# Decoder layer: self-attention, windowed rotary cross-attention, routed and shared feed-forward

A Trainium2 kernel in Tile, and a series of changes to it. Each change is traced through the code, then its result is given.

The kernel software-pipelines 64 attention sequences, 32 self and 32 cross: trip `n` runs `maxima` for one sequence, `mix` for the one two before, `turn_maxima` and `weights` for the one before, then `project` for the one three before. Preparation of later pairs and of expert chunks is cut into pieces that `spread` files in `plan` under slot `3 * n + k`, and `fill(k)` issues them. Scores use a four-bank PSUM tile, replaced after `scores.close()` by the `ps_r` tiles of the expert blocks, and everything else cycles through four one-bank tiles, while SBUF tags with a fixed number of slots hold normalised inputs, projections and rows. Routed rows are scattered to `rows_in` in DRAM, read back in 39 blocks of 128 rows, run through one expert each and scattered to `out`. `tc.manual_schedule` keeps the listed engines in written order, and tracked reads and writes of tiles supply the waits between engines.

## The inputs

The reference program's inputs, by name, type and shape:

~~~text
x: float32 [32, 128, 128]
ctx_1024: float32 [32, 128, 128]
L0_attn_w_in: float32 [384, 128]
L0_attn_b_in: float32 [384]
L0_attn_w_out: float32 [128, 128]
L0_attn_b_out: float32 [128]
L0_xattn_wq: float32 [1024, 128]
L0_xattn_wk: float32 [1024, 128]
L0_xattn_wv: float32 [1024, 128]
L0_xattn_wo: float32 [128, 1024]
L0_ffn_up: float32 [8, 256, 128]
L0_ffn_gate: float32 [8, 256, 128]
L0_ffn_down: float32 [8, 128, 256]
L0_ffn_router: float32 [8, 128]
L0_ffn_w_up_s: float32 [256, 128]
L0_ffn_w_gate_s: float32 [256, 128]
L0_ffn_w_down_s: float32 [128, 256]
~~~

## The kernel

This version passes the check below.

~~~python
from contextlib import ExitStack
import concourse.bass as bass
import concourse.tile as tile
from concourse import mybir
from concourse._compat import with_exitstack
from concourse.masks import make_identity
F32 = mybir.dt.float32
BF16 = mybir.dt.bfloat16
I32 = mybir.dt.int32
AF = mybir.ActivationFunctionType
ALU = mybir.AluOpType
AX = mybir.AxisListType
PSUM = bass.MemoryType.PSUM
P = 128
B = 32
T = 128
D = 128
NH = 16
NG = 4
HD1 = 8
HD2 = 64
VW = 16
E2 = NH * HD2
WINDOW = 32
NE = 8
FF = 256
CB = 4
NCH = B // CB
CT = CB * T
HB = 2
HT = HB * T
MASK_POOL = (0, 2)
MASK_DVE = (1, 3)
LEAD = 8
FILLS = 2
EPS = 1e-5
NEG = -1e30
ROW = 2 * D + 1
NBLK = B * T // P + NE - 1
ROWS = NE * B * T + (NBLK + 1) * P
@with_exitstack
def decoder_kernel(
    ctx: ExitStack,
    tc: tile.TileContext,
    x: bass.AP,
    ctxT: bass.AP,
    wq1: bass.AP,
    wk1: bass.AP,
    wv1: bass.AP,
    bqk1: bass.AP,
    bv1: bass.AP,
    wo1: bass.AP,
    bo1: bass.AP,
    wq2: bass.AP,
    wk2: bass.AP,
    wv2: bass.AP,
    wo2: bass.AP,
    rope: bass.AP,
    select: bass.AP,
    up: bass.AP,
    down: bass.AP,
    shared_e: bass.AP,
    router: bass.AP,
    out: bass.AP,
):
    nc = tc.nc
    out_rows = out.rearrange("b t d -> (b t) d")
    const = ctx.enter_context(tc.tile_pool(name="const", bufs=1))
    big = ctx.enter_context(tc.tile_pool(name="big", bufs=2))
    work = ctx.enter_context(tc.tile_pool(name="work", bufs=2))
    small = ctx.enter_context(tc.tile_pool(name="small", bufs=4))
    ps_b = ctx.enter_context(tc.tile_pool(name="ps_b", bufs=4, space=PSUM))
    dram = ctx.enter_context(tc.tile_pool(name="dram", bufs=1, space=bass.MemoryType.DRAM))
    scores = ctx.enter_context(ExitStack())
    ps_q = scores.enter_context(tc.tile_pool(name="ps_q", bufs=1, space=PSUM))
    E = mybir.EngineType
    ctx.enter_context(tc.manual_schedule(engines={E.PE, E.DVE, E.Activation, E.SP, E.Pool}))
    def bank(name):
        return ps_b.tile([P, 512], F32, tag="bank", name=name)
    def quad(name):
        return ps_q.tile([P, NG, 512], F32, tag="quad", name=name)
    def follow(this, name, reason):
        tc.add_manual_dep(
            this.ins, name,
            mybir.DependencyInfo(mybir.DependencyClass.Sync, mybir.DependencyReason.DATA),
            reason=reason,
        )
    x_all = const.tile([P, B, D], F32, name="x_all")
    def load(src, shape, name, eng):
        t = const.tile(shape, F32, name=name)
        eng.dma_start(out=t, in_=src)
        return t
    def load_x(c):
        bs = slice(c * CB, (c + 1) * CB)
        nc.sync.dma_start(out=x_all[:, bs, :], in_=x[bs].rearrange("b t d -> t b d"))
    for h in range(CB // HB):
        bs = slice(h * HB, (h + 1) * HB)
        nc.sync.dma_start(out=x_all[:, bs, :], in_=x[bs].rearrange("b t d -> t b d"))
    wq1_sb = load(wq1, [P, P], "wq1_sb", nc.scalar)
    wk1_sb = load(wk1, [P, P], "wk1_sb", nc.scalar)
    bqk1_sb = load(bqk1, [P, 2], "bqk1_sb", nc.scalar)
    sel_sb = load(select, [P, 2, NG], "sel_sb", nc.scalar)
    wv1_sb = load(wv1, [P, D], "wv1_sb", nc.sync)
    wo1_sb = load(wo1, [P, D], "wo1_sb", nc.sync)
    bv1_sb = load(bv1, [P, 1], "bv1_sb", nc.sync)
    bo1_sb = load(bo1.partition_broadcast(P), [P, D], "bo1_sb", nc.sync)
    load_x(1)
    rope_sb = load(rope, [P, 2, 3, T], "rope_sb", nc.sync)
    wk2_sb = load(wk2, [P, NG, 2, P], "wk2_sb", nc.sync)
    wq2_sb = load(wq2, [P, NG, 2, P], "wq2_sb", nc.sync)
    wv2_sb = load(wv2, [P, E2], "wv2_sb", nc.sync)
    wo2_sb = load(wo2, [P, E2 // P, D], "wo2_sb", nc.sync)
    for c in range(2, NCH):
        load_x(c)
    router_sb = load(router, [P, NE], "router_sb", nc.sync)
    s_all = load(shared_e, [P, 2 * FF + FF // P * D], "shared_sb", nc.sync)
    s_up = s_all[:, : 2 * FF].rearrange("p (w f) -> p w f", w=2)
    s_down = s_all[:, 2 * FF :].rearrange("p (f d) -> p f d", f=FF // P)
    mhalf = const.tile([P, CB], F32, name="mhalf")
    nc.gpsimd.memset(mhalf, -0.5)
    ident = const.tile([P, P], F32, name="ident")
    make_identity(nc, ident)
    ident_h = const.tile([P, P], BF16, name="ident_h")
    maxima = [const.tile([P, NG, 32], BF16, name=f"max{n}") for n in range(2)]
    for t in maxima:
        nc.gpsimd.memset(t, 0.0)
    parts = const.tile([P, NG, P], BF16, name="parts")
    ones_pad = const.tile([P, NG, 32], F32, name="ones_pad")
    arena = const.tile([P, 6 * 1024], F32, name="arena")
    m1 = [
        arena[:, n * 2048 : (n + 1) * 2048].rearrange("p (w j t) -> p w j t", w=2, j=NG)
        for n in range(2)
    ]
    v1 = [
        arena[:, (4 + n) * 1024 : (5 + n) * 1024].rearrange("p (i d) -> p i d", i=HB)
        for n in range(2)
    ]
    w_up = arena[:, : 4 * 1024].rearrange("p (e u f) -> p e u f", e=NE, u=2)
    w_down = arena[:, 4 * 1024 :].rearrange("p (e f d) -> p e f d", e=NE, f=FF // P)
    mask = const.tile([P, NG, T], BF16, name="mask")
    mask_t = const.tile([P, NG, T], BF16, name="mask_t")
    ones = const.tile([P, P], BF16, name="ones")
    rank = const.tile([P, NE], F32, name="rank")
    earlier = const.tile([P, P], BF16, name="earlier")
    first_row = const.tile([P, NE], F32, name="first_row")
    place = const.tile([P, B], I32, name="place")
    token = const.tile([P, B + 1], I32, name="token")
    seen = const.tile([P, NE], BF16, name="seen")
    number_of = const.tile([P, 1], F32, name="number_of")
    sums = [const.tile([P, 2 * NE], F32, name=f"sums{n}") for n in range(4)]
    blank = work.tile([P, 2, ROW], F32, tag="row", name="blank", bufs=4)
    bo_sb = const.tile([P, D], F32, name="bo_sb")
    bv_rep = const.tile([P, P], F32, name="bv_rep")
    for t in v1:
        nc.gpsimd.memset(t[:, :, : (NH + 1) * VW], 1.0)
    nc.gpsimd.memset(ones_pad, 0.0)
    for j in range(NG):
        nc.gpsimd.memset(ones_pad[:, j, j * HD1 : (j + 1) * HD1], 1.0)
    def output_bias():
        pb = bank("pb")
        nc.tensor.matmul(pb[:, :D], bv_rep, wo1_sb, start=True, stop=True)
        nc.vector.tensor_tensor(bo_sb, pb[:, :D], bo1_sb, ALU.add)
    def constants_mask(n):
        m, sign = ((mask, 1), (mask_t, -1))[n]
        pattern = [[32, NG], [-1, T]]
        part = m[:32]
        nc.gpsimd.memset(part, 0.0)
        for base, s in ((0, sign), (WINDOW, -sign)):
            nc.gpsimd.affine_select(
                out=part, in_=part, compare_op=ALU.is_ge, fill=NEG, base=base,
                pattern=[[step * s, size] for step, size in pattern], channel_multiplier=s,
            )
        for r in range(1, NG):
            nc.sync.dma_start(out=m[32 * r : 32 * r + 32], in_=part)
    def constants_routing():
        nc.gpsimd.memset(ones, 1.0)
        for t, pattern, base in ((rank, [[-1, NE]], NE), (first_row, [[B * T, NE]], 0)):
            nc.gpsimd.iota(t, pattern=pattern, base=base, channel_multiplier=0,
                           allow_small_or_imprecise_dtypes=True)
        nc.gpsimd.memset(seen, 0.0)
        nc.gpsimd.memset(earlier, 1.0)
        nc.gpsimd.affine_select(
            out=earlier, in_=earlier, compare_op=ALU.is_gt, fill=0.0,
            base=0, pattern=[[1, P]], channel_multiplier=-1,
        )
        nc.gpsimd.iota(number_of, pattern=[[0, 1]], base=0, channel_multiplier=1,
                       allow_small_or_imprecise_dtypes=True)
        for t in sums:
            nc.gpsimd.memset(t[:, :NE], 0.0)
        nc.gpsimd.iota(token, pattern=[[T, B + 1]], base=0, channel_multiplier=1)
    def constants_blank():
        nc.gpsimd.memset(blank, 0.0)
        nc.vector.tensor_copy(
            blank[:, :, 2 * D :].bitcast(I32).rearrange("p r o -> p (r o)"),
            token[:, B :].to_broadcast([P, 2]),
        )
    rows_in = dram.tile([ROWS, ROW], F32, name="rows_in")
    blanks = list(range(0, ROWS, 2 * P))
    def fill_rows(behind):
        for _ in range(min(FILLS, len(blanks))):
            r0 = blanks.pop(0)
            write = nc.sync.dma_start(
                out=rows_in[r0 : r0 + 2 * P].rearrange("(p r) d -> p r d", p=P), in_=blank
            )
            follow(write, behind.ins.name, "in parts")
    mvs = {}
    def stats(kind, b):
        st = small.tile([P, 6], F32, tag="stats", name=f"stats_{kind}{b}")
        nc.vector.bn_stats(out=st, in_=x_all[:, b, :])
        if (kind, b // 2) not in mvs:
            mvs[kind, b // 2] = small.tile(
                [P, 2, 2], F32, tag=f"mv_{kind}", name=f"mv_{kind}{b // 2}", bufs=8
            )
        nc.vector.bn_aggr(out=mvs[kind, b // 2][:, b % 2, :], in_=st)
    def normed(kind, bs, xn, eng=None):
        for n in range(0, len(bs), 2):
            name, size = f"{kind}{bs[n]}", min(2, len(bs) - n)
            mv = mvs[kind, bs[n] // 2][:, bs[n] % 2 :, :]
            rstd = small.tile([P, 2], F32, tag="rstd", name=f"rstd_{name}")
            nc.gpsimd.tensor_scalar(
                rstd[:, :size], mv[:, :size, 1:2].rearrange("p b o -> p (b o)"), EPS, None, ALU.add
            )
            nc.gpsimd.tensor_tensor(rstd[:, :size], rstd[:, :size], mhalf[:, :size], ALU.pow)
            for i in range(size):
                (eng or nc.gpsimd).tensor_scalar(
                    xn[:, n + i, :], x_all[:, bs[n + i], :], mv[:, i, 0:1], rstd[:, i : i + 1],
                    ALU.subtract, ALU.mult,
                )
    def turned(kind, bs, xn):
        name = f"{kind}{bs[0]}"
        pt = bank(f"pxn_{name}")
        for i in range(len(bs)):
            nc.tensor.transpose(pt[:, i * T : (i + 1) * T], xn[i // 2][:, i % 2, :D], ident)
        xnT = work.tile([P, len(bs) * T], F32, tag=f"xnT_{kind}", name=f"xnT_{name}")
        nc.scalar.copy(xnT, pt[:, : len(bs) * T])
        return xnT
    def prep_self(h):
        name = f"s{h}"
        st = {"v": v1[h % 2], "bs": [h * HB + i for i in range(HB)]}
        bs = st["bs"]
        def norm():
            st["xn"] = work.tile([P, HB, D], F32, tag="xn", name=f"xn_{name}")
            for b in bs:
                stats("s", b)
            normed("s", bs, st["xn"], nc.vector if h < 2 else None)
        def turn():
            st["xnT"] = turned("s", bs, [st["xn"]])
        def keep():
            xs = x_all[:, bs[0] : bs[0] + HB, :]
            nc.gpsimd.tensor_tensor(xs, xs, st["xn"], ALU.add)
            nc.gpsimd.tensor_tensor(
                xs, xs, bo_sb[:, None, :].to_broadcast([P, HB, D]), ALU.add
            )
        def project():
            if h == 0:
                nc.vector.tensor_scalar(
                    bqk1_sb[:, 0:1], bqk1_sb[:, 0:1], HD1**-0.5, None, ALU.mult
                )
            pp = bank(f"pqk_{name}")
            for which, w in ((1, wk1_sb), (0, wq1_sb)):
                nc.tensor.matmul(
                    pp[:, which * HT : (which + 1) * HT], w, st["xnT"], start=True, stop=True
                )
            for which, scale in ((1, 1.0), (0, HD1**-0.5)):
                key = "qk"[which]
                t = big.tile([P, HT], F32, tag=f"{key}1", name=f"{key}1_{name}")
                nc.scalar.activation(
                    t, pp[:, which * HT : (which + 1) * HT], AF.Identity,
                    bias=bqk1_sb[:, which : which + 1], scale=scale,
                )
                st[key], st[f"{key}m"] = t, m1[h % 2][:, which]
        def masked(which, j):
            key = "qk"[which]
            t, to, one = st[key], st[f"{key}m"][:, j, :], sel_sb[:, 0, j : j + 1]
            if h == 0 and j == MASK_POOL[1]:
                nc.scalar.activation(to, t, AF.Copy, scale=one)
            elif j in MASK_POOL:
                nc.gpsimd.tensor_scalar(to, t, one, None, ALU.mult)
            elif h < LEAD // HB and j in MASK_DVE:
                nc.vector.tensor_scalar(to, t, one, None, ALU.mult)
            else:
                nc.scalar.activation(to, t, AF.Copy, scale=one)
        def masks(which):
            for j in range(NG):
                masked(which, j)
        def values():
            pp = bank(f"pv_{name}")
            for i in range(HB):
                nc.tensor.matmul(
                    pp[:, i * D : (i + 1) * D], st["xnT"][:, i * T : (i + 1) * T], wv1_sb,
                    start=True, stop=True,
                )
            to = st["v"][:, :, : NH * VW].rearrange("p i (h c) -> p i h c", h=NH)
            nc.scalar.copy(
                to[:, :, :, :HD1], pp[:, : HB * D].rearrange("p (i h d) -> p i h d", i=HB, h=NH)
            )
        return st, [norm, turn, keep, project, lambda: masks(1), lambda: masks(0), values]
    def prep_cross(h):
        name = f"c{h}"
        st = {"bs": [h * HB + i for i in range(HB)]}
        bs = st["bs"]
        def fetch():
            st["mem"] = work.tile([P, HT], F32, tag="mem", name=f"mem_{name}", bufs=3)
            nc.sync.dma_start(out=st["mem"], in_=ctxT[:, h * HT : (h + 1) * HT])
        def norm():
            st["xn"] = work.tile([P, HB, D], F32, tag="xn_c", name=f"xn_{name}")
            normed("c", bs, st["xn"], nc.vector if h == 0 else None)
        def turn():
            st["xnT"] = turned("c", bs, [st["xn"]])
        def rotate(which, g):
            key = "qk"[which]
            if g == 0:
                st[key] = big.tile([P, NG, 2, HT], F32, tag=key, name=f"{key}2_{name}", bufs=3)
            w, src = ((wq2_sb, st.get("xnT")), (wk2_sb, st["mem"]))[which]
            tag = f"{name}_{which}_{g}"
            ps = bank(f"pr_{tag}")
            for m in range(2):
                nc.tensor.matmul(
                    ps[:, m * HT : (m + 1) * HT], w[:, g, m, :], src, start=True, stop=True
                )
            ps = ps.rearrange("p (m b t) -> p m b t", m=2, b=HB)
            cs, sc = (
                rope_sb[:, which, m : m + 2, None, :].to_broadcast([P, 2, HB, T])
                for m in range(2)
            )
            t = st[key][:, g].rearrange("p m (b t) -> p m b t", b=HB)
            u = work.tile([P, 2, HB, T], F32, tag="rope", name=f"rope_{tag}")
            nc.vector.tensor_tensor(t, ps, cs, ALU.mult)
            nc.vector.tensor_tensor(u, ps, sc, ALU.mult)
            nc.gpsimd.tensor_tensor(t[:, 0], t[:, 0], t[:, 1], ALU.subtract)
            nc.gpsimd.tensor_tensor(t[:, 1], u[:, 0], u[:, 1], ALU.add)
        def values(i, half):
            if "v" not in st:
                st["v"] = big.tile([P, HB, E2], F32, tag="v", name=f"v2_{name}")
            hs = slice(half * 512, (half + 1) * 512)
            pp = bank(f"pv_{name}_{i}_{half}")
            nc.tensor.matmul(
                pp, st["mem"][:, i * T : (i + 1) * T], wv2_sb[:, hs], start=True, stop=True
            )
            nc.scalar.copy(st["v"][:, i, hs], pp)
        k, q = ([lambda which=which, g=g: rotate(which, g) for g in range(NG)] for which in (1, 0))
        v = [lambda i=i, half=half: values(i, half) for i in range(HB) for half in range(2)]
        return st, fetch, k, [norm, turn, *q], v
    GROUPS = [slice(32 * r, 32 * r + 32) for r in range(NG)]
    class Sequence:
        def __init__(self, kind, b, i, st):
            self.kind, self.b, self.i, self.st = kind, b, i, st
            self.name = f"{kind}{b}"
            self.cols = slice(i * T, (i + 1) * T)
        def products(self, ps, a, b):
            st, cols = self.st, self.cols
            if self.kind == "self":
                for r, rows in enumerate(GROUPS):
                    nc.tensor.matmul(
                        ps[:, r, :].rearrange("p (j t) -> p j t", j=NG),
                        st[a][rows, cols], st[f"{b}m"][rows, :, cols],
                        start=True, stop=(a == "q"),
                    )
                return
            m = mask if a == "q" else mask_t
            for n, to in enumerate(GROUPS):
                for r, rows in enumerate(GROUPS):
                    nc.tensor.matmul(
                        ps[to, r, :].rearrange("p (j t) -> p j t", j=NG),
                        ident_h[rows, rows], m[rows, n, None, :].to_broadcast([32, NG, T]),
                        start=True, stop=False,
                    )
            for g in range(NG):
                for par in range(2):
                    for r, rows in enumerate(GROUPS):
                        nc.tensor.matmul(
                            ps[:, r, g * T : (g + 1) * T],
                            st[a][rows, g, par, cols], st[b][rows, g, par, cols],
                            start=False, stop=(a == "q" and g == NG - 1 and par == 1),
                        )
        def maxima(self):
            ps = quad(f"s_{self.name}")
            self.products(ps, "q", "k")
            nm = small.tile([P, NG, NG], F32, tag="nm", name=f"nm_{self.name}")
            found = nc.vector.tensor_reduce(
                nm, ps.rearrange("p r (j t) -> p r j t", j=NG), AX.X, ALU.max, negate=True
            )
            self.nm = maxima[number[self.kind, self.b] % 2]
            hi, mid, lo = (self.nm[:, :, m * NG : (m + 1) * NG] for m in range(3))
            rest = small.tile([P, NG, NG], F32, tag="nm1", name=f"nm1_{self.name}")
            nc.gpsimd.tensor_copy(hi, nm)
            nc.gpsimd.tensor_tensor(rest, nm, hi, ALU.subtract)
            nc.gpsimd.tensor_copy(mid, rest)
            nc.gpsimd.tensor_tensor(lo, rest, mid, ALU.subtract)
            return found
        def turn_maxima(self):
            pt = bank(f"nmT_{self.name}")[:, : T // 2].bitcast(BF16)
            nc.tensor.transpose(pt, self.nm.rearrange("p r c -> p (r c)"), ident_h)
            self.nmT = work.tile([P, T], BF16, tag="nmT", name=f"nmT_{self.name}")
            return nc.scalar.copy(self.nmT, pt)
        def weights(self):
            ps = quad(f"t_{self.name}")
            self.products(ps, "k", "q")
            for j in range(NG):
                for r, rows in enumerate(GROUPS):
                    nc.tensor.matmul(
                        ps[:, r, j * T : (j + 1) * T], parts[rows, j, :], self.nmT[rows],
                        start=False, stop=(j == NG - 1),
                    )
            self.p = work.tile([P, NG, NG, T], F32, tag="p", name=f"p_{self.name}", bufs=1)
            return nc.scalar.activation(
                self.p.rearrange("p r j t -> p (r j t)"), ps.rearrange("p r c -> p (r c)"), AF.Exp
            )
        def mix(self):
            v, p = self.st["v"], self.p
            if self.kind == "self":
                po = bank(f"o_{self.name}")
                for j in range(NG):
                    for r, rows in enumerate(GROUPS):
                        at = (NG * r + j) * VW
                        nc.tensor.matmul(
                            po[rows, j * T : (j + 1) * T], v[:, self.i, at : at + 32],
                            p[:, r, j, :], start=True, stop=True,
                        )
                tt = small.tile([P, NG, NG, 32], F32, tag="tt", name=f"tt_{self.name}", bufs=1)
                nc.vector.transpose(tt.rearrange("p j n c -> p (j n c)"), po)
                rc = small.tile([P, NG, NG], F32, tag="rc", name=f"rc_{self.name}")
                nc.vector.reciprocal(rc, tt[:, :, :, HD1])
                cx = small.tile([P, NG, NG, HD1], F32, tag="cx", name=f"cx_{self.name}", bufs=1)
                nc.vector.tensor_tensor(
                    cx.rearrange("p n j d -> p j n d"), tt[:, :, :, :HD1],
                    rc[:, :, :, None].to_broadcast([P, NG, NG, HD1]), ALU.mult,
                )
                self.ctx = small.tile([P, 1, T], F32, tag="ctx_s", name=f"ctx_{self.name}", bufs=2)
                nc.vector.transpose(self.ctx[:, 0, :], cx.rearrange("p n j d -> p (n j d)"))
                return
            self.sums()
            self.ctx = work.tile([P, 2 * NG, T], F32, tag="ctx", name=f"ctx_{self.name}")
            for pair in range(2):
                po = bank(f"o_{self.name}_{pair}")
                for half in range(2):
                    for k in range(2):
                        g = 2 * pair + k
                        for r, rows in enumerate(GROUPS):
                            at = (NG * g + r) * HD2 + 32 * half
                            nc.tensor.matmul(
                                po[rows, (2 * half + k) * T : (2 * half + k + 1) * T],
                                v[:, self.i, at : at + 32], p[:, r, g, :], start=True, stop=True,
                            )
                nc.vector.tensor_tensor(
                    self.ctx.rearrange("p (h g) t -> p h g t", h=2)[:, :, 2 * pair : 2 * pair + 2],
                    po.rearrange("p (h g t) -> p h g t", h=2, g=2),
                    self.rs.rearrange("p (g t) -> p g t", g=NG)[:, None, 2 * pair : 2 * pair + 2]
                    .to_broadcast([P, 2, 2, T]),
                    ALU.mult,
                )
        def sums(self):
            pd = bank(f"d_{self.name}")[:, :T]
            for g in range(NG):
                for r, rows in enumerate(GROUPS):
                    nc.tensor.matmul(
                        pd[rows], ones_pad[:, g, :], self.p[:, r, g, :],
                        start=(g == 0), stop=(g == NG - 1),
                    )
            tt = small.tile([P, NG, NG, HD1], F32, tag="cx", name=f"tt_{self.name}", bufs=1)
            nc.vector.transpose(tt.rearrange("p n g c -> p (n g c)"), pd)
            rc = small.tile([P, NG, NG], F32, tag="rc", name=f"rc_{self.name}")
            nc.vector.reciprocal(rc.rearrange("p g n -> p n g"), tt[:, :, :, 0])
            self.rs = work.tile([P, NG * T], F32, tag="rs", name=f"rs_{self.name}")
            nc.vector.transpose(
                self.rs.rearrange("p (n t) -> p n t", t=32),
                rc.rearrange("p g n -> p (g n)")[:, :, None].to_broadcast([P, NG * NG, 32]),
            )
        def project(self):
            po = bank(f"y_{self.name}")
            n, w = (1, wo1_sb[:, None, :]) if self.kind == "self" else (2 * NG, wo2_sb)
            for j in range(n):
                nc.tensor.matmul(
                    po[:, :D], self.ctx[:, j, :], w[:, j, :], start=(j == 0), stop=(j == n - 1)
                )
            xs = x_all[:, self.b, :]
            done = nc.vector.tensor_tensor(xs, po[:, :D], xs, ALU.add)
            stats("c" if self.kind == "self" else "f", self.b)
            return done
    sent = []
    between = const.tile([1, 1], F32, name="between")
    def apart(write, group, before):
        tc.declare_no_dep(write.ins, group=group, reason="no row is written twice")
        tc.add_to_no_dep_group(group, write.ins)
        before.append(write.ins.name)
        nc.gpsimd.memset(between, 0.0)
    def prep_experts(bs, eng=None):
        name = f"f{bs[0]}"
        st = {}
        CB, CT = len(bs), len(bs) * T
        mine = slice(bs[0], bs[0] + CB)
        def norm():
            st["rows"] = []
            for n in range(0, CB, 2):
                pair = bs[n : n + 2]
                row = work.tile([P, 2, ROW], F32, tag="row", name=f"row_f{pair[0]}", bufs=4)
                normed("f", pair, row[:, :, :D], eng)
                nc.gpsimd.tensor_copy(
                    row[:, : len(pair), 2 * D :].bitcast(I32).rearrange("p b o -> p (b o)"),
                    token[:, pair[0] : pair[-1] + 1],
                )
                st["rows"].append(row)
        def turn():
            st["xnT"] = turned("f", bs, st["rows"])
        def choose():
            pl = bank(f"pl_{name}")
            for i in range(CB):
                nc.tensor.matmul(
                    pl[:, i * NE : (i + 1) * NE], st["xnT"][:, i * T : (i + 1) * T], router_sb,
                    start=True, stop=True,
                )
            lg = pl[:, : CB * NE].rearrange("p (b e) -> p b e", b=CB)
            top = small.tile([P, CB], F32, tag="top", name=f"top_{name}")
            nc.vector.tensor_reduce(top, lg, AX.X, ALU.max)
            eq = small.tile([P, CB, NE], F32, tag="eq", name=f"eq_{name}")
            nc.vector.tensor_tensor(
                eq, lg, top[:, :, None].to_broadcast([P, CB, NE]), ALU.is_equal
            )
            nc.vector.tensor_tensor(
                eq, eq, rank[:, None, :].to_broadcast([P, CB, NE]), ALU.mult
            )
            first = small.tile([P, CB], F32, tag="first", name=f"first_{name}")
            nc.vector.tensor_reduce(first, eq, AX.X, ALU.max)
            oh = small.tile([P, CB, NE], BF16, tag="oh", name=f"oh_{name}")
            nc.vector.tensor_tensor(
                oh, eq, first[:, :, None].to_broadcast([P, CB, NE]), ALU.is_equal
            )
            before = small.tile([P, CB, NE], BF16, tag="before", name=f"before_{name}")
            nc.gpsimd.tensor_copy(before[:, 0, :], seen)
            for i in range(1, CB):
                nc.gpsimd.tensor_tensor(
                    before[:, i, :], before[:, i - 1, :], oh[:, i - 1, :], ALU.add
                )
            nc.gpsimd.tensor_tensor(seen, before[:, CB - 1, :], oh[:, CB - 1, :], ALU.add)
            st["oh"], st["before"] = oh, before
        def rank_rows():
            oh, before = st["oh"], st["before"]
            pr = bank(f"pr_{name}")
            nc.tensor.matmul(
                pr[:, : CB * NE], earlier, oh.rearrange("p b e -> p (b e)"), start=True, stop=False
            )
            nc.tensor.matmul(
                pr[:, : CB * NE], ones, before.rearrange("p b e -> p (b e)"), start=False, stop=True
            )
            row = small.tile([P, CB, NE], F32, tag="where", name=f"where_{name}")
            nc.vector.tensor_tensor(
                row, pr[:, : CB * NE].rearrange("p (b e) -> p b e", b=CB),
                first_row[:, None, :].to_broadcast([P, CB, NE]), ALU.add,
            )
            nc.vector.tensor_tensor(row, row, oh, ALU.mult)
            at = small.tile([P, CB], F32, tag="at", name=f"at_{name}")
            nc.vector.tensor_reduce(at, row, AX.X, ALU.add)
            nc.vector.tensor_copy(place[:, mine], at)
        def hidden(f):
            if f == 0:
                st["h"] = work.tile([P, FF // P, CT], F32, tag="h", name=f"h_{name}", bufs=1)
            fs = slice(f * P, (f + 1) * P)
            pg = bank(f"pg_{name}_{f}")
            nc.tensor.matmul(pg[:, :CT], s_up[:, 0, fs], st["xnT"], start=True, stop=True)
            pu = bank(f"pu_{name}_{f}")
            nc.tensor.matmul(pu[:, :CT], s_up[:, 1, fs], st["xnT"], start=True, stop=True)
            sg = work.tile([P, CT], F32, tag="rs", name=f"sg_{name}_{f}")
            nc.scalar.activation(sg, pg[:, :CT], AF.Silu)
            nc.vector.tensor_tensor(st["h"][:, f, :], pu[:, :CT], sg, ALU.mult)
        def shared():
            py = bank(f"py_{name}")
            for i in range(CB):
                for f in range(FF // P):
                    nc.tensor.matmul(
                        py[:, i * D : (i + 1) * D], st["h"][:, f, i * T : (i + 1) * T],
                        s_down[:, f, :], start=(f == 0), stop=(f == FF // P - 1),
                    )
            py = py[:, :CT].rearrange("p (b d) -> p b d", b=CB)
            for row, n in zip(st["rows"], range(0, CB, 2)):
                size = min(2, CB - n)
                nc.vector.tensor_tensor(
                    row[:, :size, D : 2 * D], py[:, n : n + size],
                    x_all[:, bs[n] : bs[n] + size, :], ALU.add,
                )
        def send():
            assert not blanks
            for i, b in enumerate(bs):
                apart(
                    nc.gpsimd.indirect_dma_start(
                        out=rows_in, out_offset=bass.IndirectOffsetOnAxis(place[:, b : b + 1], 0),
                        in_=st["rows"][i // 2][:, i % 2, :], in_offset=None,
                    ),
                    "sent", sent,
                )
        return [
            norm, turn, choose, lambda: (hidden(0), hidden(1)), rank_rows, shared, send
        ]
    order = [("self", b) for b in range(LEAD)]
    for b in range(B):
        order.append(("cross", b))
        if b + LEAD < B:
            order.append(("self", b + LEAD))
    number = {s: n for n, s in enumerate(order)}
    plan = {}
    def spread(pieces, first, end):
        for i, piece in enumerate(pieces):
            plan.setdefault(int(3 * (first + i * (end - first) / len(pieces))), []).append(piece)
    state = {}
    for h in range(B // HB):
        state["self", h], pieces = prep_self(h)
        if h == 0:
            now = pieces
        else:
            if h == 1:
                ahead = pieces
                continue
            end = number["self", h * HB]
            first = number["self", (h - 2) * HB + 1] + 2 if h > 1 else 0
            before = number["self", (h - 1) * HB]
            spread(pieces[:1], before - 1, before)
            spread(pieces[1:3], max(1 / 3, before), before + 2 / 3)
            spread(pieces[3:], max(first, end - 3, before + 2 / 3), end)
    for h in range(B // HB):
        state["cross", h], fetch, k, q, values = prep_cross(h)
        end = number["cross", h * HB]
        spread([fetch], max(0, end - 8), end)
        ready = number["self", h * HB + 1] + 4
        first = number["cross", (h - 3) * HB + 1] + 3 if h > 2 else 0
        if ready < end - 4:
            pieces = [q[0], k[0], k[1], q[1], k[2], q[2], k[3], *q[3:]]
            spread(pieces, max(first, end - 7, ready), end)
        else:
            spread(k, max(first, end - 4), end - 1)
            spread(q, max(first, ready - 2 / 3), end)
        spread(values, max(0, number["cross", (h - 2) * HB + 1] + 3 if h > 1 else end - 1), end + 2)
    for c in range(NCH - 1):
        first = number["cross", c * CB + CB - 1] + 4
        spread(
            prep_experts([c * CB + i for i in range(CB)]), first, min(first + 8, len(order) + 2)
        )
    last = [prep_experts([B - 4, B - 3]), prep_experts([B - 2, B - 1], nc.vector)]
    spread(last[0][:4], number["cross", B - 3] + 4, len(order) + 3)
    plan.setdefault(3 * (len(order) + 2) + 1, []).insert(0, last[1][0])
    late = [
        lambda: constants_mask(0), lambda: constants_mask(1), constants_routing, constants_blank
    ]
    for i, make in enumerate(late):
        plan.setdefault(3 * (1 + i) + 2, []).append(make)
    for piece in (now[0], ahead[0], now[1], now[3], now[4], now[6], ahead[1], now[5]):
        piece()
    nc.scalar.copy(ident_h, ident)
    nc.vector.tensor_copy(bv_rep, bv1_sb.to_broadcast([P, P]))
    nc.vector.tensor_copy(parts, sel_sb[:, 1, :, None].to_broadcast([P, NG, P]))
    for place_in, pieces in (
        (0, [output_bias, now[2], ahead[3]]), (3, [ahead[4]]), (4, [ahead[5], ahead[6]]),
        (5, [ahead[2]]),
    ):
        plan.setdefault(place_in, [])[:0] = pieces
    seqs = []
    for n in range(len(order) + 3):
        if n < len(order):
            kind, b = order[n]
            seqs.append(Sequence(kind, b, b % HB, state[kind, b // HB]))
        marks = []
        def at(m):
            return seqs[m] if 0 <= m < len(seqs) else None
        def fill(k):
            for piece in plan.pop(3 * n + k, []):
                piece()
        if n < len(order):
            marks.append(at(n).maxima())
        if s := at(n - 2):
            s.mix()
        fill(0)
        if n <= len(order) and (s := at(n - 1)):
            marks.append(s.turn_maxima())
            marks.append(s.weights())
        if s := at(n - 3):
            marks.append(s.project())
        fill(1)
        fill(2)
        for behind in marks if n > len(late) else ():
            fill_rows(behind)
        if n == number["self", B - 1] + 4:
            nc.sync.dma_start(out=w_up, in_=up)
            nc.sync.dma_start(out=w_down, in_=down)
    assert not plan and not blanks
    for half, n in ((0, 4), (1, 1), (0, 5), (1, 2), (0, 6), (1, 3), (1, 4), (1, 5), (1, 6)):
        last[half][n]()
    blocks = const.tile([P, 2], I32, name="blocks")
    pc = bank("pc")
    nc.tensor.matmul(pc[:, :NE], ones, seen, start=True, stop=True)
    need = sums[0][:, NE:]
    nc.vector.tensor_scalar(
        need, pc[:, :NE], 1.0 / P, 0.5 - 0.5 / P, ALU.mult, ALU.add
    )
    nc.vector.tensor_scalar(need, need, 2.0**23, 2.0**23, ALU.add, ALU.subtract)
    for n in range(3):
        nc.vector.tensor_tensor(
            sums[n + 1][:, NE:], sums[n][:, NE:], sums[n][:, NE - 2**n : 2 * NE - 2**n], ALU.add
        )
    past = small.tile([P, NE], F32, name="past", bufs=1)
    nc.vector.tensor_scalar(past, sums[3][:, NE:], number_of[:, 0:1], None, ALU.is_le)
    expert = small.tile([P, 1], F32, name="expert", bufs=1)
    nc.vector.tensor_reduce(expert, past, AX.X, ALU.add)
    nc.vector.tensor_tensor(past, past, need, ALU.mult)
    start = small.tile([P, 1], F32, name="start", bufs=1)
    nc.vector.tensor_reduce(start, past, AX.X, ALU.add)
    nc.vector.tensor_scalar(blocks[:, 0:1], expert, float(NE - 1), None, ALU.min)
    nc.vector.tensor_scalar(
        start, start, number_of[:, 0:1], -float(P), ALU.subtract, ALU.mult
    )
    nc.vector.tensor_scalar(expert, expert, float(B * T), None, ALU.mult)
    nc.vector.tensor_tensor(blocks[:, 1:2], start, expert, ALU.add)
    RB = 7
    held = {}
    def block_rows(n):
        m = n // RB
        if m not in held:
            tag = "qk"[m % 2]
            held[m] = big.tile([P, RB, ROW], F32, tag=tag, name=f"xb_{m}", bufs=3)
        return held[m][:, n % RB, :]
    scores.close()
    ps_r = ctx.enter_context(tc.tile_pool(name="ps_r", bufs=2, space=PSUM))
    done = []
    class Block:
        def __init__(self, n):
            self.n = n
        def load(self):
            n = self.n
            row = nc.sync.value_load(blocks[n : n + 1, 1:2], min_val=0, max_val=ROWS - P)
            self.xb = block_rows(n)
            read = nc.sync.dma_start(out=self.xb, in_=rows_in[bass.ds(row, P), :])
            for name in sent:
                follow(read, name, "any row may be the write's")
        def turn(self):
            n = self.n
            pt = ps_r.tile([P, P], F32, tag="xbt", name=f"xbt_{n}")
            nc.tensor.transpose(pt, self.xb[:, :D], ident)
            self.xbT = work.tile([P, P], F32, tag="yb", name=f"xbT_{n}", bufs=3)
            nc.vector.tensor_copy(self.xbT, pt)
        def hidden(self):
            n = self.n
            self.e = nc.tensor.value_load(blocks[n : n + 1, 0:1], min_val=0, max_val=NE - 1)
            self.pu = bank(f"pu_{n}")
            nc.tensor.matmul(
                self.pu, self.xbT, w_up[:, bass.ds(self.e, 1)].rearrange("p o u f -> p (o u f)"),
                start=True, stop=True,
            )
            self.sg = work.tile([P, FF], F32, tag="xn", name=f"sg_{n}")
            nc.scalar.activation(self.sg, self.pu[:, :FF], AF.Silu)
        def gate(self):
            self.h = work.tile([P, FF], F32, tag="xn_c", name=f"hb_{self.n}")
            nc.vector.tensor_tensor(self.h, self.pu[:, FF:], self.sg, ALU.mult)
        def turn_hidden(self):
            n = self.n
            ph = ps_r.tile([P, FF], F32, tag="ph", name=f"ph_{n}")
            for f in range(FF // P):
                nc.tensor.transpose(
                    ph[:, f * P : (f + 1) * P], self.h[:, f * P : (f + 1) * P], ident
                )
            self.hT = work.tile([P, FF], F32, tag="xnT_s", name=f"hT_{n}")
            nc.scalar.copy(self.hT, ph)
        def result(self):
            n = self.n
            py = bank(f"pyb_{n}")[:, :D]
            for f in range(FF // P):
                nc.tensor.matmul(
                    py, self.hT[:, f * P : (f + 1) * P],
                    w_down[:, bass.ds(self.e, 1), f, :].rearrange("p o d -> p (o d)"),
                    start=(f == 0), stop=(f == FF // P - 1),
                )
            nc.vector.tensor_tensor(
                self.xb[:, :D], py, self.xb[:, D : 2 * D], ALU.add
            )
            apart(
                nc.gpsimd.indirect_dma_start(
                    out=out_rows,
                    out_offset=bass.IndirectOffsetOnAxis(self.xb[:, 2 * D :].bitcast(I32), 0),
                    in_=self.xb[:, :D], in_offset=None, bounds_check=B * T - 1, oob_is_err=False,
                ),
                "done", done,
            )
    work_list = [Block(n) for n in range(NBLK)]
    for block in work_list:
        block.load()
    work_list[0].turn()
    for n in range(NBLK + 2):
        if n < NBLK:
            work_list[n].hidden()
        if n + 1 < NBLK:
            work_list[n + 1].turn()
        if n >= 2:
            work_list[n - 2].result()
        if 1 <= n <= NBLK:
            work_list[n - 1].turn_hidden()
        if n < NBLK:
            work_list[n].gate()
def _arranged(v):
    import numpy as np
    v = {k: np.asarray(a) for k, a in v.items()}
    f = np.float32
    def pairs(w):
        return w.reshape(NG, NG, HD2 // 2, 2, D).transpose(4, 0, 3, 1, 2).reshape(D, NG, 2, P)
    w_in, b_in = v["L0_attn_w_in"], v["L0_attn_b_in"]
    rows = np.arange(P)[:, None] % 32
    select = np.stack(
        [rows // HD1 == np.arange(NG), (rows < 3 * NG) & (rows % NG == np.arange(NG))], axis=1
    ).astype(f)
    freqs = (1.0 / f(10000.0) ** (np.arange(0, HD2, 2, dtype=f) / f(HD2))).astype(f)
    ang = (np.arange(T, dtype=f)[:, None] * freqs[None, :]).astype(f)
    cos, sin = (np.tile(t(ang).astype(f).T, (NG, 1)) for t in (np.cos, np.sin))
    scale = f(HD2**-0.5)
    arrays = {
        "x": v["x"],
        "ctxT": v["ctx_1024"].reshape(B * T, D).T,
        "wq1": w_in[:D].T,
        "wk1": w_in[D : 2 * D].T,
        "wv1": w_in[2 * D :].T,
        "bqk1": b_in[: 2 * D].reshape(2, D).T,
        "bv1": b_in[2 * D :, None],
        "wo1": v["L0_attn_w_out"].T,
        "bo1": v["L0_attn_b_out"],
        "wq2": pairs(v["L0_xattn_wq"]),
        "wk2": pairs(v["L0_xattn_wk"]),
        "wv2": v["L0_xattn_wv"].T,
        "wo2": v["L0_xattn_wo"].T.reshape(NG, NG, 2, 32, D).transpose(1, 3, 2, 0, 4)
        .reshape(P, E2 // P, D),
        "rope": np.stack(
            [np.stack([c, s, c], axis=1) for c, s in ((cos * scale, sin * scale), (cos, sin))],
            axis=1,
        ),
        "select": select,
        "up": np.stack([v["L0_ffn_gate"], v["L0_ffn_up"]], axis=1).transpose(3, 0, 1, 2),
        "down": v["L0_ffn_down"].reshape(NE, D, FF // P, P).transpose(3, 0, 2, 1),
        "shared": np.concatenate(
            [
                v["L0_ffn_w_gate_s"].T,
                v["L0_ffn_w_up_s"].T,
                v["L0_ffn_w_down_s"].reshape(D, FF // P, P).transpose(2, 1, 0).reshape(P, -1),
            ],
            axis=1,
        ),
        "router": v["L0_ffn_router"].T,
    }
    return {k: np.ascontiguousarray(a) for k, a in arrays.items()}
def kernel(**inputs):
    import concourse.bacc as bacc
    from concourse.bass_utils import run_bass_kernel_spmd
    nc = bacc.Bacc("TRN2", target_bir_lowering=False, num_devices=1)
    arrays, args = {}, []
    for name, a in _arranged(inputs).items():
        arrays[f"in_{name}_dram"] = a
        args.append(
            nc.dram_tensor(
                f"in_{name}_dram", a.shape, mybir.dt.from_np(a.dtype), kind="ExternalInput"
            ).ap()
        )
    args.append(nc.dram_tensor("out_0_dram", (B, T, D), F32, kind="ExternalOutput").ap())
    with tile.TileContext(nc) as tc:
        decoder_kernel(tc, *args)
    r = run_bass_kernel_spmd(nc, [arrays], core_ids=[0])
    return r.results[0]["out_0_dram"]
~~~

## The check

Each version is built for the chip and then run in the instruction-level simulator with its race detector on. The run must end, and the outputs must be finite and agree with the reference within bounds. A version can fail by a data race (a PSUM bank conflict among them), a semaphore race, a deadlock, NaN or inf, wrong values, a read of memory that it has not written, or a refusal by the build. The simulator fills memory that was never written with NaN and refuses most reads of bytes that still belong to an earlier tile. Tile gives a tile its slot at its first write; tiles of one tag take their slots in the order in which the code first writes them, while other ready work may be reordered; a deadlock over slots is found when the kernel is built.

## Change 1, to the kernel above

~~~diff
--- before.py
+++ after.py
@@ -641,14 +641,15 @@
     ]
     for i, make in enumerate(late):
         plan.setdefault(3 * (1 + i) + 2, []).append(make)
-    for piece in (now[0], ahead[0], now[1], now[3], now[4], now[6], ahead[1], now[5]):
-        piece()
-    nc.scalar.copy(ident_h, ident)
-    nc.vector.tensor_copy(bv_rep, bv1_sb.to_broadcast([P, P]))
-    nc.vector.tensor_copy(parts, sel_sb[:, 1, :, None].to_broadcast([P, NG, P]))
+    for n in (0, 1, 3, 4, 5, 6):
+        now[n]()
+    def constants_first():
+        nc.vector.tensor_copy(ident_h, ident)
+        nc.vector.tensor_copy(parts, sel_sb[:, 1, :, None].to_broadcast([P, NG, P]))
+        nc.vector.tensor_copy(bv_rep, bv1_sb.to_broadcast([P, P]))
     for place_in, pieces in (
-        (0, [output_bias, now[2], ahead[3]]), (3, [ahead[4]]), (4, [ahead[5], ahead[6]]),
-        (5, [ahead[2]]),
+        (0, [ahead[0], constants_first]), (3, [ahead[1]]), (4, [output_bias, now[2], ahead[3]]),
+        (5, [ahead[4], ahead[5], ahead[6], ahead[2]]),
     ):
         plan.setdefault(place_in, [])[:0] = pieces
     seqs = []
~~~

The change runs only the first pair's pieces up front, moves the `ident_h`, `parts` and `bv_rep` copies into `constants_first`, and issues `output_bias`, `now[2]` and the second pair's pieces later in `plan`. Two things are to be checked: whether `constants_first` writes `ident_h` and `parts` before `turn_maxima` and `weights` read them, and whether `keep`'s read of `xn_s0` precedes the first write of `xn_s2` under tag `xn`.

`constants_first` sits in slot 0 of `plan`, and `fill(0)` runs that slot at `n = 0`. `turn_maxima` and `weights` are called for `at(n - 1)`, which is `None` until `n = 1`. Both copies stand one trip ahead of their first readers, so this place holds.

Tag `xn` takes the default `bufs=2` of `work`. `now[0]` writes `xn_s0` before the loop and `ahead[0]` writes `xn_s1` in slot 0, so both slots are taken. For `h = 2`, `before` is 2, so `spread(pieces[:1], before - 1, before)` files its norm in slot 3, where `normed` writes `xn_s2` on `nc.gpsimd`. The last reader of `xn_s0` is `now[2]`, the first pair's `keep`, in slot 4. The last reader of `xn_s1` is `ahead[2]`, in slot 5. Both read on `nc.gpsimd`.

`tc.manual_schedule` names `E.Pool`, and the Trainium skill's page "PSUM — Partial Sum Buffer" calls the GpSimdE queue strict FIFO. The write of `xn_s2` waits for `keep` to free a slot, and `keep` stands behind that write on the same queue. Neither can move.

Verdict: it deadlocks.

Result: the version deadlocked.

~~~text
DeadlockException: Deadlock detected!
Tile xn_s2_243 (needed by I-254, InstTensorScalarPtr from kernel.py::225) is waiting for a slot of tag 'xn' of pool 'work' (bufs=2); all of that tag's slots are held by xn_s0_158, xn_s1_208.
If the tiles on a line above must be live at the same time, raise bufs= for their tag or give some of them another tag.
  line 856, in kernel: with tile.TileContext(nc) as tc:
~~~

## Change 2, to the kernel above

~~~diff
--- before.py
+++ after.py
@@ -150,7 +150,6 @@
     sums = [const.tile([P, 2 * NE], F32, name=f"sums{n}") for n in range(4)]
     blank = work.tile([P, 2, ROW], F32, tag="row", name="blank", bufs=4)
     bo_sb = const.tile([P, D], F32, name="bo_sb")
-    bv_rep = const.tile([P, P], F32, name="bv_rep")
     for t in v1:
         nc.gpsimd.memset(t[:, :, : (NH + 1) * VW], 1.0)
     nc.gpsimd.memset(ones_pad, 0.0)
@@ -252,10 +251,6 @@
                 xs, xs, bo_sb[:, None, :].to_broadcast([P, HB, D]), ALU.add
             )
         def project():
-            if h == 0:
-                nc.vector.tensor_scalar(
-                    bqk1_sb[:, 0:1], bqk1_sb[:, 0:1], HD1**-0.5, None, ALU.mult
-                )
             pp = bank(f"pqk_{name}")
             for which, w in ((1, wk1_sb), (0, wq1_sb)):
                 nc.tensor.matmul(
@@ -607,12 +602,12 @@
             now = pieces
         else:
             if h == 1:
-                ahead = pieces
-                continue
+                ahead = pieces[0]
             end = number["self", h * HB]
             first = number["self", (h - 2) * HB + 1] + 2 if h > 1 else 0
             before = number["self", (h - 1) * HB]
-            spread(pieces[:1], before - 1, before)
+            if h > 1:
+                spread(pieces[:1], before - 1, before)
             spread(pieces[1:3], max(1 / 3, before), before + 2 / 3)
             spread(pieces[3:], max(first, end - 3, before + 2 / 3), end)
     for h in range(B // HB):
@@ -641,16 +636,16 @@
     ]
     for i, make in enumerate(late):
         plan.setdefault(3 * (1 + i) + 2, []).append(make)
-    for piece in (now[0], ahead[0], now[1], now[3], now[4], now[6], ahead[1], now[5]):
+    now[0]()
+    nc.vector.tensor_scalar(bqk1_sb[:, 0:1], bqk1_sb[:, 0:1], HD1**-0.5, None, ALU.mult)
+    for piece in (now[1], now[3], now[4], now[5], now[6], ahead):
         piece()
-    nc.scalar.copy(ident_h, ident)
+    bv_rep = const.tile([P, P], F32, name="bv_rep")
     nc.vector.tensor_copy(bv_rep, bv1_sb.to_broadcast([P, P]))
+    nc.vector.tensor_copy(ident_h, ident)
     nc.vector.tensor_copy(parts, sel_sb[:, 1, :, None].to_broadcast([P, NG, P]))
-    for place_in, pieces in (
-        (0, [output_bias, now[2], ahead[3]]), (3, [ahead[4]]), (4, [ahead[5], ahead[6]]),
-        (5, [ahead[2]]),
-    ):
-        plan.setdefault(place_in, [])[:0] = pieces
+    plan.setdefault(0, []).insert(0, output_bias)
+    plan[0].insert(1, now[2])
     seqs = []
     for n in range(len(order) + 3):
         if n < len(order):
~~~

The change moves the scaling of `bqk1_sb` out of `project`, lets `spread` place all of the second pair's pieces but its norm, and copies `ident_h` on the vector engine. Two things are to be checked: whether `bqk1_sb[:, 0:1]` is scaled exactly once before `project` reads it, and whether the second pair's pieces are issued after `output_bias` writes `bo_sb` and before `maxima` reads their products.

The line `nc.vector.tensor_scalar(bqk1_sb[:, 0:1], bqk1_sb[:, 0:1], HD1**-0.5, None, ALU.mult)` now stands once, after `now[0]()` and before the loop that calls `now[3]`, the first pair's `project`. `project` itself only reads the column as `bias=`. One multiplication precedes every read.

For `h = 1`, `end` is 2 and `before` is `number["self", 0]`, which is 0. `spread(pieces[1:3], ...)` runs from 1/3 to 2/3 and files turn and keep in slot 1. `spread(pieces[3:], ...)` runs from 2/3 to 2 in steps of 1/3 and files the other four in slots 2 to 5. `output_bias` and `now[2]` head slot 0, so `bo_sb` is written ahead of the second pair's keep. Sequence 2 reaches `maxima` at `n = 2`, after slot 5.

`xn_s2` is first written in slot 3, behind `now[2]`, the last reader of `xn_s0`. `bv_rep` is bound before `output_bias` is called, and `ident_h` is copied before the first `turn_maxima`.

Verdict: it passes the check.

Result: the version passed the check.

## Change 3, on top of change 2

~~~diff
--- before.py
+++ after.py
@@ -485,18 +485,14 @@
         CB, CT = len(bs), len(bs) * T
         mine = slice(bs[0], bs[0] + CB)
         def norm():
-            st["rows"] = []
-            for n in range(0, CB, 2):
-                pair = bs[n : n + 2]
-                row = work.tile([P, 2, ROW], F32, tag="row", name=f"row_f{pair[0]}", bufs=4)
-                normed("f", pair, row[:, :, :D], eng)
-                nc.gpsimd.tensor_copy(
-                    row[:, : len(pair), 2 * D :].bitcast(I32).rearrange("p b o -> p (b o)"),
-                    token[:, pair[0] : pair[-1] + 1],
-                )
-                st["rows"].append(row)
+            st["row"] = work.tile([P, CB, ROW], F32, tag="row", name=f"row_{name}")
+            normed("f", bs, st["row"][:, :, :D], eng)
+            nc.gpsimd.tensor_copy(
+                st["row"][:, :, 2 * D :].bitcast(I32).rearrange("p b o -> p (b o)"),
+                token[:, mine],
+            )
         def turn():
-            st["xnT"] = turned("f", bs, st["rows"])
+            st["xnT"] = turned("f", bs, st["row"][:, :, :D])
         def choose():
             pl = bank(f"pl_{name}")
             for i in range(CB):
@@ -565,13 +561,10 @@
                         py[:, i * D : (i + 1) * D], st["h"][:, f, i * T : (i + 1) * T],
                         s_down[:, f, :], start=(f == 0), stop=(f == FF // P - 1),
                     )
-            py = py[:, :CT].rearrange("p (b d) -> p b d", b=CB)
-            for row, n in zip(st["rows"], range(0, CB, 2)):
-                size = min(2, CB - n)
-                nc.vector.tensor_tensor(
-                    row[:, :size, D : 2 * D], py[:, n : n + size],
-                    x_all[:, bs[n] : bs[n] + size, :], ALU.add,
-                )
+            nc.vector.tensor_tensor(
+                st["row"][:, :, D : 2 * D], py[:, :CT].rearrange("p (b d) -> p b d", b=CB),
+                x_all[:, mine, :], ALU.add,
+            )
         def send():
             assert not blanks
             for i, b in enumerate(bs):
~~~

The change replaces the two-sequence tiles in `st["rows"]` by one tile `st["row"]` for all sequences of a `prep_experts` call, allocated without `bufs=4`. Two things are to be checked: whether `turned` and `send` reach the rows by the key and shape that `norm` now stores, and whether `blank` and the new tiles agree on the slots of tag `row` and fit there.

`turned` reads `xn[i // 2][:, i % 2, :D]`, which picks a tile from a list. The new call hands it `st["row"][:, :, :D]`, so `xn[i // 2]` would index the partition axis instead. `send` still reads `st["rows"][i // 2]`, a key that no line sets any more. Both are faults, and each waits for its own slot: for the first chunk `spread` runs seven pieces from 18 to 26, which puts norm in slot 54, turn in slot 57 and send in slot 74.

`blank` is allocated near the top with `tag="row"` and `bufs=4`. The new tile carries the same tag and no `bufs`, so it takes the 2 of `work`. Sizes may differ within a tag: 4 × 257 × 4 = 4112 bytes per partition against 2056 for `blank`, and slots take the larger. The count may not, because one tag shares one set of slots.

At `n = 18`, `fill(0)` calls norm, and its `work.tile` asks for 2 slots where `blank` fixed 4. The build stops there, ahead of `turned` and `send`.

Verdict: the build refuses it.

Result: the version was refused by the build.

~~~text
AssertionError: In a pool, same tags must have the same bufs, align_bytes and offset, but bufs 2 != 4 or align_bytes 32 != 32 or offset None != None for row
  line 844, in kernel: decoder_kernel(tc, *args)
  line 657, in decoder_kernel: fill(0)
  line 652, in fill: piece()
  line 488, in norm: st["row"] = work.tile([P, CB, ROW], F32, tag="row", name=f"row_{name}")
~~~

## Change 4, to the kernel above

~~~diff
--- before.py
+++ after.py
@@ -490,18 +490,14 @@
         CB, CT = len(bs), len(bs) * T
         mine = slice(bs[0], bs[0] + CB)
         def norm():
-            st["rows"] = []
-            for n in range(0, CB, 2):
-                pair = bs[n : n + 2]
-                row = work.tile([P, 2, ROW], F32, tag="row", name=f"row_f{pair[0]}", bufs=4)
-                normed("f", pair, row[:, :, :D], eng)
-                nc.gpsimd.tensor_copy(
-                    row[:, : len(pair), 2 * D :].bitcast(I32).rearrange("p b o -> p (b o)"),
-                    token[:, pair[0] : pair[-1] + 1],
-                )
-                st["rows"].append(row)
+            st["row"] = work.tile([P, CB, ROW], F32, tag="row", name=f"row_{name}")
+            normed("f", bs, st["row"][:, :, :D], eng)
+            nc.gpsimd.tensor_copy(
+                st["row"][:, :, 2 * D :].bitcast(I32).rearrange("p b o -> p (b o)"),
+                token[:, mine],
+            )
         def turn():
-            st["xnT"] = turned("f", bs, st["rows"])
+            st["xnT"] = turned("f", bs, st["row"][:, :, :D])
         def choose():
             pl = bank(f"pl_{name}")
             for i in range(CB):
@@ -570,13 +566,10 @@
                         py[:, i * D : (i + 1) * D], st["h"][:, f, i * T : (i + 1) * T],
                         s_down[:, f, :], start=(f == 0), stop=(f == FF // P - 1),
                     )
-            py = py[:, :CT].rearrange("p (b d) -> p b d", b=CB)
-            for row, n in zip(st["rows"], range(0, CB, 2)):
-                size = min(2, CB - n)
-                nc.vector.tensor_tensor(
-                    row[:, :size, D : 2 * D], py[:, n : n + size],
-                    x_all[:, bs[n] : bs[n] + size, :], ALU.add,
-                )
+            nc.vector.tensor_tensor(
+                st["row"][:, :, D : 2 * D], py[:, :CT].rearrange("p (b d) -> p b d", b=CB),
+                x_all[:, mine, :], ALU.add,
+            )
         def send():
             assert not blanks
             for i, b in enumerate(bs):
@@ -641,14 +634,13 @@
     ]
     for i, make in enumerate(late):
         plan.setdefault(3 * (1 + i) + 2, []).append(make)
-    for piece in (now[0], ahead[0], now[1], now[3], now[4], now[6], ahead[1], now[5]):
-        piece()
-    nc.scalar.copy(ident_h, ident)
+    for n in (0, 1, 3, 4, 5, 6):
+        now[n]()
     nc.vector.tensor_copy(bv_rep, bv1_sb.to_broadcast([P, P]))
     nc.vector.tensor_copy(parts, sel_sb[:, 1, :, None].to_broadcast([P, NG, P]))
     for place_in, pieces in (
-        (0, [output_bias, now[2], ahead[3]]), (3, [ahead[4]]), (4, [ahead[5], ahead[6]]),
-        (5, [ahead[2]]),
+        (0, [output_bias, now[2], ahead[0], lambda: nc.vector.tensor_copy(ident_h, ident)]),
+        (3, [ahead[1]]), (4, [ahead[3]]), (5, [ahead[4], ahead[5], ahead[6], ahead[2]]),
     ):
         plan.setdefault(place_in, [])[:0] = pieces
     seqs = []
~~~

The change keeps each expert chunk's rows in one tile `st["row"]` without `bufs=4`, and issues the second pair's pieces and the `ident_h` copy later through `plan`. Two things are to be checked: whether the slots of tag `row` suit both `blank` and the larger tiles, and whether `turned` and `send` reach the rows by the key and shape that `norm` now stores.

`blank = work.tile([P, 2, ROW], F32, tag="row", name="blank", bufs=4)` runs near the top and fixes four slots for tag `row`. The new line in `norm`, `st["row"] = work.tile([P, CB, ROW], F32, tag="row", name=f"row_{name}")`, gives no `bufs`, so it takes the pool's 2. Size is no obstacle, since a slot takes the larger of 2056 and 4112 bytes per partition. The number of slots is one property of the tag, and here it would be both 4 and 2.

The first chunk's pieces are spread from 18 to 26, so norm lies in slot 54. At `n = 18`, `fill(0)` calls it, and the build refuses the tile at that line.

`turned` still indexes `xn[i // 2]` as a list, while it now receives one access pattern whose first axis is partitions. `send` still reads `st["rows"]`, which is never set. These are further faults, but turn is in slot 57 and send in slot 74, so the build has stopped before either is called.

Verdict: the build refuses it.

Result: the version was refused by the build.

~~~text
AssertionError: In a pool, same tags must have the same bufs, align_bytes and offset, but bufs 2 != 4 or align_bytes 32 != 32 or offset None != None for row
  line 848, in kernel: decoder_kernel(tc, *args)
  line 661, in decoder_kernel: fill(0)
  line 656, in fill: piece()
  line 493, in norm: st["row"] = work.tile([P, CB, ROW], F32, tag="row", name=f"row_{name}")
~~~

## Change 5, to the kernel above

~~~diff
--- before.py
+++ after.py
@@ -641,14 +641,13 @@
     ]
     for i, make in enumerate(late):
         plan.setdefault(3 * (1 + i) + 2, []).append(make)
-    for piece in (now[0], ahead[0], now[1], now[3], now[4], now[6], ahead[1], now[5]):
-        piece()
-    nc.scalar.copy(ident_h, ident)
+    for n in (0, 1, 3, 4, 5, 6):
+        now[n]()
     nc.vector.tensor_copy(bv_rep, bv1_sb.to_broadcast([P, P]))
     nc.vector.tensor_copy(parts, sel_sb[:, 1, :, None].to_broadcast([P, NG, P]))
     for place_in, pieces in (
-        (0, [output_bias, now[2], ahead[3]]), (3, [ahead[4]]), (4, [ahead[5], ahead[6]]),
-        (5, [ahead[2]]),
+        (0, [output_bias, now[2], ahead[0], lambda: nc.vector.tensor_copy(ident_h, ident)]),
+        (3, [ahead[1]]), (4, [ahead[3]]), (5, [ahead[4], ahead[5], ahead[6], ahead[2]]),
     ):
         plan.setdefault(place_in, [])[:0] = pieces
     seqs = []
~~~

The change runs only the first pair's pieces up front and issues the second pair's pieces and the `ident_h` copy, now on the vector engine, from `plan`. Two things are to be checked: whether `now[2]` reads `xn_s0` before `xn_s2` is first written under tag `xn`, and whether `ident_h` is written before the first `turn_maxima` transposes with it.

Slot 0 begins with `output_bias`, `now[2]`, `ahead[0]` and the copy of `ident_h`. `now[2]` is the first pair's `keep`, whose `nc.gpsimd.tensor_tensor(xs, xs, st["xn"], ALU.add)` is the last read of `xn_s0`. `ahead[0]` takes the second of the two `xn` slots for `xn_s1`. The norm for `h = 2` lies in slot 3 behind `ahead[1]`, and its `normed` writes `xn_s2` on `nc.gpsimd`. `tc.manual_schedule` names `E.Pool`, so `keep` goes first there and frees its slot. `xn_s3` is written in slot 9, after `ahead[1]` in slot 3 and `ahead[2]` in slot 5 have read `xn_s1`.

`fill(0)` issues the `ident_h` copy at `n = 0`. `turn_maxima` needs `at(n - 1)`, which first exists at `n = 1`, so the copy precedes the first transpose with it.

`output_bias` writes `bo_sb` just ahead of `now[2]`. The second pair's projection and masks fill slots 4 and 5, both in trip 1, and `maxima` for sequence 2 opens trip 2.

Verdict: it passes the check.

Result: the version passed the check.

## Change 6, on top of change 2

~~~diff
--- before.py
+++ after.py
@@ -125,6 +125,8 @@
     for t in maxima:
         nc.gpsimd.memset(t, 0.0)
     parts = const.tile([P, NG, P], BF16, name="parts")
+    nc.vector.tensor_copy(parts, sel_sb[:, 1, :, None].to_broadcast([P, NG, P]))
+    nc.vector.tensor_scalar(bqk1_sb[:, 0:1], bqk1_sb[:, 0:1], HD1**-0.5, None, ALU.mult)
     ones_pad = const.tile([P, NG, 32], F32, name="ones_pad")
     arena = const.tile([P, 6 * 1024], F32, name="arena")
     m1 = [
@@ -148,7 +150,7 @@
     seen = const.tile([P, NE], BF16, name="seen")
     number_of = const.tile([P, 1], F32, name="number_of")
     sums = [const.tile([P, 2 * NE], F32, name=f"sums{n}") for n in range(4)]
-    blank = work.tile([P, 2, ROW], F32, tag="row", name="blank", bufs=4)
+    blank = work.tile([P, 2, ROW], F32, tag="row", name="blank")
     bo_sb = const.tile([P, D], F32, name="bo_sb")
     for t in v1:
         nc.gpsimd.memset(t[:, :, : (NH + 1) * VW], 1.0)
@@ -156,6 +158,8 @@
     for j in range(NG):
         nc.gpsimd.memset(ones_pad[:, j, j * HD1 : (j + 1) * HD1], 1.0)
     def output_bias():
+        bv_rep = const.tile([P, P], F32, name="bv_rep")
+        nc.vector.tensor_copy(bv_rep, bv1_sb.to_broadcast([P, P]))
         pb = bank("pb")
         nc.tensor.matmul(pb[:, :D], bv_rep, wo1_sb, start=True, stop=True)
         nc.vector.tensor_tensor(bo_sb, pb[:, :D], bo1_sb, ALU.add)
@@ -640,8 +644,6 @@
     nc.vector.tensor_scalar(bqk1_sb[:, 0:1], bqk1_sb[:, 0:1], HD1**-0.5, None, ALU.mult)
     for piece in (now[1], now[3], now[4], now[5], now[6], ahead):
         piece()
-    bv_rep = const.tile([P, P], F32, name="bv_rep")
-    nc.vector.tensor_copy(bv_rep, bv1_sb.to_broadcast([P, P]))
     nc.vector.tensor_copy(ident_h, ident)
     nc.vector.tensor_copy(parts, sel_sb[:, 1, :, None].to_broadcast([P, NG, P]))
     plan.setdefault(0, []).insert(0, output_bias)
~~~

The change adds early writes of `parts` and of the scaled `bqk1_sb` column, drops `bufs=4` from `blank`, and creates `bv_rep` inside `output_bias`. Two things are to be checked: whether `blank` and the tiles of `prep_experts` agree on the slots of tag `row`, and whether `bqk1_sb[:, 0:1]` is multiplied by `HD1**-0.5` exactly once before `project` reads it.

`blank = work.tile([P, 2, ROW], F32, tag="row", name="blank")` now carries no `bufs`, so it opens tag `row` with the 2 of `work`. The norm of `prep_experts` is unchanged and asks for the same tag with `bufs=4`. Both shapes are `[P, 2, ROW]`, so only the count differs. Tiles of one tag share one set of slots, and that set cannot number both 2 and 4.

The first chunk's pieces are spread from `number["cross", 3] + 4`, which is 18, so its norm is in slot 54. At `n = 18`, `fill(0)` calls norm, and the build refuses its `work.tile` line.

`bqk1_sb[:, 0:1]` is multiplied by the new line after `parts` and again by the kept line after `now[0]()`. Two factors of `HD1**-0.5` make 1/8 in place of 0.354, so the query bias would be wrong. That is a second fault, but it shows only in computed values, and the build ends before any program exists. The repeated `parts` copy writes equal values.

Verdict: the build refuses it.

Result: the version was refused by the build.

~~~text
AssertionError: In a pool, same tags must have the same bufs, align_bytes and offset, but bufs 4 != 2 or align_bytes 32 != 32 or offset None != None for row
  line 853, in kernel: decoder_kernel(tc, *args)
  line 666, in decoder_kernel: fill(0)
  line 661, in fill: piece()
  line 495, in norm: row = work.tile([P, 2, ROW], F32, tag="row", name=f"row_f{pair[0]}", bufs=4)
~~~
